# Building the adjacency rows on GpSimd straight from key and threshold, with the ScalarE sign pass kept for its row count

A Trainium2 kernel in raw Bass, reviewed for correctness before it was run.

## The reference

~~~python
import numpy as np
import jax
import jax.numpy as jnp
def _softmax(x, axis=-1):
    return jax.nn.softmax(x, axis=axis)
def _gelu(x):
    return jax.nn.gelu(x, approximate=True)
def _silu(x):
    return jax.nn.silu(x)
def _sigmoid(x):
    return jax.nn.sigmoid(x)
def _layernorm(x, axis=-1, eps=1e-05):
    m = jnp.mean(x, axis=axis, keepdims=True)
    v = jnp.var(x, axis=axis, keepdims=True)
    return (x - m) / jnp.sqrt(v + eps)
def _scatter_add(tgt, idx, src, axis=0):
    return tgt.at[idx].add(src)
def _segment_sum(src, seg, n):
    return jax.ops.segment_sum(src, seg, n)
kernel_name = 'mk_conv_preact_d1_conv_nchw256_r2_ec796a'
def setup_inputs(seed: int=0):
    np.random.seed(seed)
    _w = jnp.asarray
    def _rec_inputs():
        import jax
        import jax.numpy as jnp
        _gk = jax.random.key(seed)
        x = -0.0002928 + 1 * jax.random.normal(jax.random.fold_in(_gk, 1), (4, 128, 32, 32), jnp.float32)
        return x
    x = _rec_inputs()
    def _L0_conv_setup():
        import jax, jax.numpy as jnp
        import numpy as np
        THRESHOLD = 10.0
        K = 24
        EPS = 1e-09
        BN_EPS = 1e-05
        key = jax.random.key(seed)
        k0, k1, k2, k3 = jax.random.split(key, 4)
        B, C, H, W = (4, 128, 32, 32)
        x = jax.random.normal(k0, (B, C, H, W), jnp.float32)
        fc_w = jax.random.normal(k1, (C, C), jnp.float32) * (1.0 / np.sqrt(C))
        fc_b = jax.random.normal(k2, (C,), jnp.float32) * 0.01
        dist_w = jax.random.normal(k3, (32, C), jnp.float32) * (1.0 / np.sqrt(C))
        bn_gamma = jnp.ones((C,), jnp.float32)
        bn_beta = jnp.zeros((C,), jnp.float32)
        return {'x': x, 'fc_w': fc_w, 'fc_b': fc_b, 'dist_w': dist_w, 'bn_gamma': bn_gamma, 'bn_beta': bn_beta}
    _L0_conv_all = _L0_conv_setup()
    _L0_conv_in = {k: v for k, v in _L0_conv_all.items() if k in ('fc_w', 'fc_b', 'dist_w', 'bn_gamma', 'bn_beta')}
    del _L0_conv_all
    return {'x': x, 'L0_conv_fc_w': _L0_conv_in['fc_w'], 'L0_conv_fc_b': _L0_conv_in['fc_b'], 'L0_conv_dist_w': _L0_conv_in['dist_w'], 'L0_conv_bn_gamma': _L0_conv_in['bn_gamma'], 'L0_conv_bn_beta': _L0_conv_in['bn_beta']}
def reference(x, L0_conv_fc_w, L0_conv_fc_b, L0_conv_dist_w, L0_conv_bn_gamma, L0_conv_bn_beta):
    import jax
    import jax.numpy as jnp
    def _L0_conv_ref(x, fc_w, fc_b, dist_w, bn_gamma, bn_beta):
        import jax, jax.numpy as jnp
        import numpy as np
        THRESHOLD = 10.0
        K = 24
        EPS = 1e-09
        BN_EPS = 1e-05
        B, C, H, W = x.shape
        N = H * W
        x_flat = x.reshape(B, C, N).transpose(0, 2, 1)
        emb = jnp.einsum('bnc,ec->bne', x_flat, dist_w)
        sq = jnp.sum(emb * emb, axis=-1)
        d2 = sq[:, :, None] + sq[:, None, :] - 2.0 * jnp.einsum('bne,bme->bnm', emb, emb)
        dist = jnp.sqrt(jnp.clip(d2, 0.0))
        _, idx = jax.lax.top_k(-dist, K)
        bi = jnp.arange(B)[:, None, None]
        ni = jnp.arange(N)[None, :, None]
        knn_mask = jnp.zeros((B, N, N), bool).at[bi, ni, idx].set(True)
        adj = knn_mask & (dist <= THRESHOLD)
        adj = adj | jnp.eye(N, dtype=bool)[None]
        adj_f = adj.astype(x.dtype)
        X_lin = x_flat @ fc_w.T + fc_b
        Dv = jnp.clip(jnp.sum(adj_f, axis=2), EPS, None)
        De = jnp.clip(jnp.sum(adj_f, axis=1), EPS, None)
        H_De_inv = adj_f / De[:, None, :]
        S = H_De_inv @ adj_f.transpose(0, 2, 1) / Dv[:, :, None]
        out_flat = S @ X_lin + x_flat
        out = out_flat.transpose(0, 2, 1).reshape(B, C, H, W)
        mean = jnp.mean(out, axis=(0, 2, 3))
        var = jnp.var(out, axis=(0, 2, 3))
        o = (out - mean[None, :, None, None]) * jax.lax.rsqrt(var[None, :, None, None] + BN_EPS)
        o = o * bn_gamma[None, :, None, None] + bn_beta[None, :, None, None]
        return o * jax.nn.sigmoid(o)
    def _gn(v, G=32, eps=1e-05):
        B_, C_, H_, W_ = v.shape
        g = v.reshape(B_, G, C_ // G, H_, W_)
        m = jnp.mean(g, axis=(2, 3, 4), keepdims=True)
        s = jnp.var(g, axis=(2, 3, 4), keepdims=True)
        return ((g - m) / jnp.sqrt(s + eps)).reshape(v.shape)
    def _ln_c(v, eps=1e-06):
        m = jnp.mean(v, axis=1, keepdims=True)
        s = jnp.var(v, axis=1, keepdims=True)
        return (v - m) / jnp.sqrt(s + eps)
    def _ln_t(v, eps=1e-05):
        m = jnp.mean(v, axis=-1, keepdims=True)
        s = jnp.var(v, axis=-1, keepdims=True)
        return (v - m) / jnp.sqrt(s + eps)
    def _to_tokens(v):
        B_, C_, H_, W_ = v.shape
        return v.reshape(B_, C_, H_ * W_).transpose(0, 2, 1)
    def _from_tokens(t, like):
        B_, C_, H_, W_ = like.shape
        return t.transpose(0, 2, 1).reshape(B_, C_, H_, W_)
    x = x + _L0_conv_ref(_gn(x), L0_conv_fc_w, L0_conv_fc_b, L0_conv_dist_w, L0_conv_bn_gamma, L0_conv_bn_beta)
    return x
_drawn_inputs = setup_inputs
def setup_inputs(seed=0):
    import zlib
    import numpy as np
    out = dict(_drawn_inputs(seed))
    spreads = {'L0_conv_bn_gamma': (1.0, 0.2), 'L0_conv_bn_beta': (0.0, 0.1)}
    factors = {}
    for name, (base, spread) in spreads.items():
        noise = np.random.default_rng([zlib.crc32(name.encode()), seed]).standard_normal(out[name].shape)
        drawn = base * np.exp(spread * noise) if base else spread * noise
        out[name] = jnp.asarray(drawn.astype(out[name].dtype))
    for name, factor in factors.items():
        out[name] = (out[name] * factor).astype(out[name].dtype)
    return out
~~~

## The kernel before

This version passed the check below.

Parts that the change does not touch are left out, as marked.

~~~python
from contextlib import ExitStack
import concourse.bass as bass
from concourse import mybir
from concourse.alu_op_type import AluOpType as ALU
import numpy as np
ACT = mybir.ActivationFunctionType
AX = mybir.AxisListType
F32 = mybir.dt.float32
BF16 = mybir.dt.bfloat16
I32 = mybir.dt.int32
P = 128
B, C, N, E = 4, 128, 1024, 32
TILES = N // P
ALL = B * TILES
HALF = N // 2
TH = TILES // 2
PIECES = 3
NEAREST = 24
CHUNK = 64
CHUNKS = N // CHUNK
GROUP = 4
GN_EPS, BN_EPS, DEG_EPS = 1e-5, 1e-5, 1e-9
assert GN_EPS == BN_EPS
KEYS = 8
HS = TILES
SIGNS = 3
THRS = 4
FLAGS = 4
XBUFS = 3
LAG = 3
AHEAD = 4
T_STEP = LAG + 1
EMB_STEPS = {0: 1, 5: 2, 10: 3}
X_STEPS = {3: [(1, 0)], 4: [(1, 1)], 8: [(2, 0)], 9: [(2, 1)], 18: [(3, 0), (3, 1)]}
T_BLOCKS = HALF // (C + 1)
T_BANKS = -(-TILES // T_BLOCKS)
ROWS = E + 2
SECOND = P // 2
LAST_IN = -float(np.nextafter(np.float32(100), np.float32(200))) / 2
FIRST_OUT = -float(np.nextafter(np.float32(-2 * LAST_IN), np.float32(200))) / 2
FULL = N - 2 * NEAREST
UNDER = P * FULL - 0.5
UNDER_BITS = int(np.float32(UNDER).view(np.int32))
KEY_SCALE = float(np.nextafter(np.float32(1), np.float32(0)))
SELF_NOISE = 2.0 ** -11
SELF_MOST = 49.0
LOWEST = -3.0e38
HIGHEST = -1.0e-20
C_GROUP, C_IDENT, C_SQ, C_LR = 0, P, 2 * P, 3 * P
C_ONE = C_LR + 4
C_END = C_ONE + 1
def constants():
    c = np.zeros((P, C_END), np.float32)
    c[:, C_GROUP:C_GROUP + P] = np.kron(np.eye(P // GROUP), np.full((GROUP, GROUP), 1.0 / GROUP))
    c[:, C_IDENT:C_IDENT + P] = np.eye(P)
    c[:, C_ONE] = 1.0
    for row in (0, SECOND):
        for copy in (0, SECOND):
            c[row:row + E, C_SQ + copy + E:C_SQ + copy + E + 2] = -0.5
        c[row:row + E, C_LR] = c[row:row + E, C_LR + 2] = 1.0
        c[row + E, C_LR + 1] = c[row + E + 1, C_LR] = 1.0
        c[row + E, C_LR + 2] = c[row + E + 1, C_LR + 3] = 1.0
    return c
def halves():
    return [(h, slice(h * HALF, (h + 1) * HALF)) for h in range(2)]
def build(nc, x, fc_wT, fc_b, dist_wide, gamma, beta, const, norm_rows, inv_rows, out):
    ctx = ExitStack()
    with ctx:
        def sb(name, shape, dt=F32):
            return ctx.enter_context(nc.sbuf_tensor(name, shape, dt))
        def ps(name, shape, dt=F32):
            return ctx.enter_context(nc.psum_tensor(name, shape, dt))
        def sem(name):
            return ctx.enter_context(nc.semaphore(name))
        x_sb = sb("x_sb", [P, B, N])
        xn = sb("xn", [P, B, N])
        y = xn
        cst = sb("cst", [P, C_END])
        wT = sb("wT", [P, C])
        dW = sb("dW", [P, P])
        gb = sb("gb", [P, 2])
        bias = sb("bias", [P, 1])
        ident_b = sb("ident_b", [P, P], BF16)
        gn_stats = sb("gn_stats", [P, B, 2, 6])
        gn_mv = sb("gn_mv", [P, B, 2])
        gn_dm = sb("gn_dm", [P, B])
        gn_q = sb("gn_q", [P, B])
        gn_nm = sb("gn_nm", [P, B])
        gn_sd = sb("gn_sd", [P, B])
        gn_rs = sb("gn_rs", [P, B])
        eps_col = sb("eps_col", [P, 1])
        warm = sb("warm", [P, 1])
        filler = sb("filler", [P, HALF], BF16)
        esq = sb("esq", [P, N])
        left = sb("left", [P, 2, N])
        right = sb("right", [P, 2, N])
        nsq = sb("nsq", [P, B, TILES])
        vast = sb("vast", [P, TILES])
        noise = sb("noise", [P, B, TILES])
        x32 = sb("x32", [P, N])
        xr32 = sb("xr32", [P, N])
        xp = sb("xp", [P, XBUFS, TILES, PIECES * C + 1], BF16)
        key = sb("key", [P, KEYS, N])
        cand = sb("cand", [P, 2, CHUNKS, 8])
        cwork = sb("cwork", [P, 2, CHUNKS * 8])
        top = sb("top", [P, 3, 8])
        thr = sb("thr", [P, THRS])
        low = sb("low", [P, THRS])
        least = sb("least", [P, 1])
        work = sb("work", [P, N])
        sign = sb("sign", [P, SIGNS, N], BF16)
        H = sb("H", [P, HS, N], BF16)
        HT = sb("HT", [P, 2, TILES, N], BF16)
        cs = sb("cs", [P, B, TILES])
        picked = sb("picked", [P, 1])
        rdv = sb("rdv", [P, B, TILES])
        rde = sb("rde", [P, TILES])
        t32 = sb("t32", [P, N])
        tr32 = sb("tr32", [P, N])
        tp = sb("tp", [P, 2, PIECES, N], BF16)
        dvb = sb("dvb", [P, 2, N])
        prod = sb("prod", [P, 2, HALF])
        bn_st = sb("bn_st", [P, B * 2 + 1, 6])
        bn_mv = sb("bn_mv", [P, 2])
        centre = sb("centre", [P, 2])
        bn_s = sb("bn_s", [P, 4])
        pg = ps("pg", [P, 2, HALF])
        pt = ps("pt", [P, T_BANKS, HALF])
        po = ps("po", [P, 2, HALF])
        misc = ps("misc", [P, HALF])
        names = ("const_in d_in w_in x_in0 x_in1 x_in23 out_done setup ones_cols gstat gmean gdm gvar l_first gsd gscale "
                 "xn0_ready xn_ready filled drained po_filled po_drained e_sq n_filled l0_made l_made r_made norm_out norm_in "
                 "x_hi x_res x_mid "
                 "x_lo limited signed lowered flagged flag_read clipped noise_made key_used h_ready h_used t_scaled t_hi t_res "
                 "t_mid t_lo rdv_ready rdv_out dvb_in spread dvb_made o_ready o_used y_ready step slow_step stats_done bn_sd "
                 "bn_affine silu_done summed filler_set").split()
        s = {n: sem("s_" + n) for n in names}
        ht_in = [sem(f"s_ht_in{t}") for t in range(TILES)]
        def x_cols(b, t, q, wide=C):
            at = q * C + (q > 0)
            return xp[:, b % XBUFS, t, at:at + wide]
        T_GROUPS = [[(0, 3), (3, 1)], [(4, 2), (6, 2)]]
        def flag_at(k):
            row = k % FLAGS * (P // FLAGS)
            return misc[row:row + 1, 0:1]
        def least_at(k):
            row = k % FLAGS * (P // FLAGS)
            return least[row:row + 1, 0:1]
        g_sums = [misc, misc, pt[:, 0, :]]
        block = ctx.enter_context(nc.Block())
        first_pairs = [("key", 0, t) for t in range(AHEAD)]
        def pairs_of_step(b, t):
            got = []
            k = b * TILES + t + AHEAD
            if k < ALL:
                got.append(("key", k // TILES, k % TILES))
            if (B - 1, 0) in X_STEPS.get(b * TILES + t, []):
                got.append(("x", B - 1, 0))
            return got
        pair = {f: p for p, f in enumerate(first_pairs + [f for b in range(B) for t in range(TILES)
                                                           for f in pairs_of_step(b, t)])}
        po_pair = {("emb", 0): 0, ("x", 0): 1, ("emb", 1): 2, ("x", 1): 3, ("emb", 2): 4, ("x", 2): 5, ("emb", 3): 6}
        def x_bank(b, h):
            return (po if ("x", b) in po_pair else pg)[:, h, :]
        GATHER = {}
        for b in range(1, B):
            for t in range(T_STEP, TILES):
                GATHER[b, t] = (b - 1, (12, 14, 14, 8)[t - T_STEP] if b == B - 1 else 8)
            if b + 1 < B:
                GATHER[b + 1, 0] = GATHER[b + 1, 1] = (b - 1, 8)
        RELEASE = {k: [k - LAG] if k >= LAG else [] for k in range(ALL)}
        RELEASE.update({ALL - 3: [ALL - 6, ALL - 5], ALL - 2: [ALL - 4, ALL - 3], ALL - 1: [ALL - 2], ALL: [ALL - 1]})
        def parts(b):
            return [(0, HALF), (HALF, 3 * HALF // 2), (3 * HALF // 2, N)] if b == B - 1 else [(0, HALF), (HALF, N)]
        def out_bank(b, i):
            a, z = parts(b)[i]
            return (pt if b == B - 1 else po)[:, i, 0:z - a]
        SILUS = [(b, a, z) for b in range(B) for a, z in ([(0, HALF), (HALF, N)] if b == 0 else
                                                          parts(b) if b == B - 1 else [(0, N)])]
        SUMS = [(b, a, z) for b in range(B) for a, z in parts(b)]
        def silus_before(b, z):
            return 1 + [sb == b and sa < z <= sz for sb, sa, sz in SILUS].index(True)
        @block.sync
        def _(sp):
            sp.dma_start(x_sb[:, 0, 0:HALF], x[0, :, 0:HALF]).then_inc(s["x_in0"], 16)
            sp.dma_start(cst[:, :], const).then_inc(s["const_in"], 16)
            sp.wait_ge(s["x_in0"], 32)
            sp.dma_start(x_sb[:, 1, :], x[1]).then_inc(s["x_in1"], 16)
# ... lines 189 to 207 left out
            def transpose(b, t):
# ... lines 209 to 211 left out
                sp.wait_ge(s["h_ready"], k + 1)
                sp.dma_start_transpose(HT[:, b % 2, :, t * P:(t + 1) * P], H[:, k % HS, :])\
                    .then_inc(ht_in[t], 16)
            norms_out(0)
            norms_in(0)
# ... lines 217 to 235 left out
        def _(pe):
# ... lines 237 to 279 left out
            def fill_key(b, t):
                p = pair["key", b, t]
                for h, cols in halves():
                    if t == 0:
# ... lines 284 to 299 left out
            def flag(k):
                pe.wait_ge(s["lowered"], k + 1)
                if k >= FLAGS:
                    pe.wait_ge(s["flag_read"], k - FLAGS + 1)
                pe.matmul(flag_at(k), low[:, k % THRS:k % THRS + 1], cst[:, C_ONE:C_ONE + 1], start=True,
                          stop=True).then_inc(s["flagged"], 1)
            def scatter(k):
# ... lines 307 to 315 left out
                for j in range(TILES):
                    lhs = H[:, k % HS, j * P:(j + 1) * P]
                    at = j % T_BLOCKS * (C + 1)
                    for q in range(PIECES):
                        wide = C + 1 if q == 0 else C
                        mm = pe.matmul(pt[:, j // T_BLOCKS, at:at + wide], lhs, x_cols(b, t, q, wide),
                                       start=(t == 0 and j % T_BLOCKS == 0 and q == 0),
                                       stop=(t == TILES - 1 and q == PIECES - 1), skip_group_check=True)
                mm.then_inc(s["h_used"], 1)
            gathered = [0] * B
            def gather_order(b):
# ... lines 327 to 330 left out
            def gather(b, n):
                for i in range(gathered[b], gathered[b] + n):
                    (part, q), j = gather_order(b)[i // TILES], i % TILES
                    a, z = parts(b)[part]
                    if i == 0:
                        for t in range(TILES):
                            pe.wait_ge(ht_in[t], 16 * (b + 1))
                    if q == 0 and j == 0 and b == 0:
                        pe.wait_ge(s["po_drained"], 2 * po_pair["emb", B - 1] + part + 1)
# ... lines 340 to 405 left out
                        gather(*GATHER[b, t])
                    if k < LAG:
                        keep_busy(3)
            flag(ALL - 1)
            scatter(ALL - 2)
            scatter(ALL - 1)
            spread_inverse(B - 1)
            gather(B - 1, len(parts(B - 1)) * PIECES * TILES)
        @block.scalar
        def _(act):
            act.dma_start(x_sb[:, 0, HALF:N], x[0, :, HALF:N]).then_inc(s["x_in0"], 16)
            act.dma_start(dW[:, :], dist_wide).then_inc(s["d_in"], 16)
            act.dma_start(wT[:, :], fc_wT).then_inc(s["w_in"], 16)
            act.dma_start(bias[:, :], fc_b).then_inc(s["w_in"], 16)
            act.dma_start(gb[:, 0:1], gamma).then_inc(s["w_in"], 16)
            act.dma_start(gb[:, 1:2], beta).then_inc(s["w_in"], 16)
            act.wait_ge(s["setup"], 1)
            act.activation(warm[:, :], eps_col[:, :], ACT.Sqrt)
            def group_sd(k, a, z):
                act.wait_ge(s["gvar"], k + 1)
                act.activation(gn_sd[:, a:z], g_sums[k][:, B:B + z - a], ACT.Sqrt, bias=eps_col[:, :]).then_inc(s["gsd"], 1)
            def squares(b):
                for h, cols in halves():
                    act.wait_ge(s["po_filled"], 2 * po_pair["emb", b] + h + 1)
                    act.activation(esq[:, cols], po[:, h, :], ACT.Square).then_inc(s["e_sq"], 1)
            def copy_left(b, rows, a, z):
                return act.activation(left[rows, b % 2, a:z], po[rows, a // HALF, a % HALF:a % HALF + z - a],
                                      ACT.Identity, scale=cst[rows, C_LR:C_LR + 1], bias=cst[rows, C_LR + 1:C_LR + 2])
            def first_operands():
                act.wait_ge(s["n_filled"], 1)
                copy_left(0, slice(SECOND, P), 0, HALF).then_inc(s["l0_made"], 1)
                act.wait_ge(s["l_first"], 1)
                copy_left(0, slice(0, SECOND), P, HALF).then_inc(s["l0_made"], 1)
            def first_operands_end():
                act.wait_ge(s["n_filled"], 2)
                act.wait_ge(s["r_made"], 2)
                copy_left(0, slice(0, P), HALF, N).then_inc(s["l0_made"], 1)
                for h in range(2):
                    act.wait_ge(s["l0_made"], 2 + h)
                    act.sem_inc(s["po_drained"], 1)
            def operands(b, h):
                cols = slice(h * HALF, (h + 1) * HALF)
                act.wait_ge(s["n_filled"], 2 * b + h + 1)
                if b > 1:
                    act.wait_ge(s["norm_out"], 16 * b)
                copy_left(b, slice(0, P), h * HALF, (h + 1) * HALF).then_inc(s["l_made"], 1)
                act.activation(right[:, b % 2, cols], po[:, h, :], ACT.Identity, scale=cst[:, C_LR + 2:C_LR + 3],
                               bias=cst[:, C_LR + 3:C_LR + 4]).then_inc(s["r_made"], 1)
                act.wait_ge(s["l_made"], 2 * (b - 1) + h + 1)
                act.wait_ge(s["r_made"], 2 * b + h + 1)
                act.sem_inc(s["po_drained"], 1)
            def drain_x(b, h):
                cols = slice(h * HALF, (h + 1) * HALF)
                if ("x", b) in po_pair:
                    act.wait_ge(s["po_filled"], 2 * po_pair["x", b] + h + 1)
                else:
                    act.wait_ge(s["filled"], 2 * pair["x", b, 0] + h + 1)
                if b > 0:
                    act.wait_ge(s["x_lo"], 2 * (b - 1) + h + 1)
                if b >= XBUFS:
                    act.wait_ge(s["h_used"], TILES * (b - XBUFS + 1))
                act.activation(x32[:, cols], x_bank(b, h), ACT.Copy).then_inc(s["x_hi"], 1)
                act.wait_ge(s["x_hi"], 4 * b + 2 * h + 1)
                act.sem_inc(s["po_drained" if ("x", b) in po_pair else "drained"], 1)
                act.activation(x_cols(b, slice(h * TH, (h + 1) * TH), 0),
                               x32[:, cols].rearrange("p (t c) -> p t c", c=C), ACT.Copy).then_inc(s["x_hi"], 1)
            def drain_key(b, t):
                p = pair["key", b, t]
                k = b * TILES + t
                for h, cols in halves():
                    act.wait_ge(s["filled"], 2 * p + h + 1)
                    if h == 0 and k >= KEYS:
                        act.wait_ge(s["key_used"], k - KEYS + 1)
                    act.activation(key[:, k % KEYS, cols], pg[:, h, :], ACT.Copy).then_inc(s["drained"], 1)
            def mark(k):
                b, t = divmod(k, TILES)
                act.wait_ge(s["limited"], k + 1)
                if k >= SIGNS:
                    act.wait_ge(s["clipped"], k - SIGNS + 1)
                act.activation(sign[:, k % SIGNS, :], key[:, k % KEYS, :], ACT.Sign, scale=-KEY_SCALE,
                               bias=thr[:, k % THRS:k % THRS + 1], accum_out=cs[:, b, t:t + 1]).then_inc(s["signed"], 1)
            def t_high(b):
                for h, cols in halves():
                    act.wait_ge(s["t_scaled"], 2 * b + h + 1)
                    if h == 0 and b > 1:
                        act.wait_ge(s["o_ready"], 2 * (b - 1))
                    act.activation(tp[:, b % 2, 0, cols], t32[:, cols], ACT.Copy).then_inc(s["t_hi"], 1)
            def t_middle(b):
                for h, cols in halves():
                    act.wait_ge(s["t_res"], 2 * b + h + 1)
                    act.activation(tp[:, b % 2, 1, cols], tr32[:, cols], ACT.Copy).then_inc(s["t_mid"], 1)
            def spread_copy(b):
                for h, cols in halves():
                    act.wait_ge(s["spread"], h + 1)
                    act.activation(dvb[:, b % 2, cols], pg[:, h, :], ACT.Copy).then_inc(s["dvb_made"], 1)
            group_sd(0, 0, 1)
            squares(0)
            first_operands()
            drain_key(0, 0)
            group_sd(1, 1, 2)
            drain_key(0, 1)
            first_operands_end()
            drain_key(0, 2)
            for h in range(2):
                drain_x(0, h)
            drain_key(0, 3)
            for b in range(B):
                for t in range(TILES):
                    k = b * TILES + t
                    if k > 0:
                        mark(k - 1)
                    if k == 2:
                        group_sd(2, 2, B)
                    if k - 2 in EMB_STEPS:
                        operands(EMB_STEPS[k - 2], 1)
                    if b > 0 and t == T_STEP:
                        t_high(b - 1)
                    if b > 0 and t == T_STEP + 1:
                        t_middle(b - 1)
                    if k + AHEAD < ALL:
                        drain_key((k + AHEAD) // TILES, (k + AHEAD) % TILES)
                    if k in EMB_STEPS:
                        squares(EMB_STEPS[k])
                    if k - 1 in EMB_STEPS:
                        operands(EMB_STEPS[k - 1], 0)
                    for bb, h in X_STEPS.get(k, []):
                        drain_x(bb, h)
            mark(ALL - 1)
            t_high(B - 1)
            t_middle(B - 1)
            spread_copy(B - 1)
            act.wait_ge(s["stats_done"], 1)
            act.activation(bn_s[:, 0:1], bn_mv[:, 1:2], ACT.Sqrt, bias=eps_col[:, :]).then_inc(s["bn_sd"], 1)
            act.wait_ge(s["bn_affine"], 2)
            for b, a, z in SILUS:
                act.activation(y[:, b, a:z], y[:, b, a:z], ACT.Silu, scale=bn_s[:, 2:3],
                               bias=bn_s[:, 3:4]).then_inc(s["silu_done"], 1)
        @block.gpsimd
        def _(pool):
            pool.memset(filler[:, :], 1.0).then_inc(s["filler_set"], 1)
            pool.memset(eps_col[:, :], GN_EPS).then_inc(s["setup"], 1)
            def normalise(b):
                pool.tensor_scalar(xn[:, b, :], x_sb[:, b, :], gn_nm[:, b:b + 1], gn_rs[:, b:b + 1],
                                   ALU.add, ALU.mult).then_inc(s["xn_ready"], 1)
            def x_tiles(a, h):
                return a[:, h * HALF:(h + 1) * HALF].rearrange("p (t c) -> p t c", c=C)
            def x_piece(b, h, q):
                return x_cols(b, slice(h * TH, (h + 1) * TH), q)
            def x_pieces(b, h):
                pool.wait_ge(s["x_hi"], 4 * b + 2 * h + 2)
                pool.tensor_tensor(x_tiles(xr32, h), x_tiles(x32, h), x_piece(b, h, 0), ALU.subtract)\
                    .then_inc(s["x_res"], 1)
                pool.wait_ge(s["x_res"], 2 * b + h + 1)
                pool.tensor_copy(x_piece(b, h, 1), x_tiles(xr32, h)).then_inc(s["x_mid"], 1)
                pool.wait_ge(s["x_mid"], 2 * b + h + 1)
                pool.tensor_tensor(x_piece(b, h, 2), x_tiles(xr32, h), x_piece(b, h, 1), ALU.subtract)\
                    .then_inc(s["x_lo"], 1)
            def t_residual(b):
                for h, cols in halves():
                    pool.wait_ge(s["t_hi"], 2 * b + h + 1)
                    pool.tensor_tensor(tr32[:, cols], t32[:, cols], tp[:, b % 2, 0, cols], ALU.subtract)\
                        .then_inc(s["t_res"], 1)
            def t_low(b):
                for h, cols in halves():
                    pool.wait_ge(s["t_mid"], 2 * b + h + 1)
                    pool.tensor_tensor(tp[:, b % 2, 2, cols], tr32[:, cols], tp[:, b % 2, 1, cols], ALU.subtract)\
                        .then_inc(s["t_lo"], 1)
            def residual(b, h):
                pool.wait_ge(s["o_used"], 2 * b + h + 1)
                pool.tensor_tensor(y[:, b, h * HALF:(h + 1) * HALF], prod[:, h, :], xn[:, b, h * HALF:(h + 1) * HALF],
                                   ALU.add).then_inc(s["y_ready"], 1)
            def adjacency(k):
                b, t = divmod(k, TILES)
                pool.wait_ge(s["signed"], k + 1)
                if k >= THRS:
                    pool.wait_ge(s["flagged"], k - THRS + 1)
                pool.tensor_scalar(low[:, k % THRS:k % THRS + 1], cs[:, b, t:t + 1], float(FULL), -float(N), ALU.min,
                                   ALU.max).then_inc(s["lowered"], 1)
                if k >= HS:
                    pool.wait_ge(s["h_used"], k - HS + 1)
                    pool.wait_ge(ht_in[k % HS], 16 * (k // HS))
                pool.tensor_scalar(H[:, k % HS, :], sign[:, k % SIGNS, :], -1.0, -0.5, ALU.add, ALU.mult)\
                    .then_inc(s["clipped"], 1)
            def self_noise(b):
                pool.wait_ge(s["norm_in"], 16 * (b + 1))
                if b > 0:
                    pool.wait_ge(s["noise_made"], 3 * b)
                pool.tensor_scalar(vast[:, :], nsq[:, b, :], -SELF_MOST / SELF_NOISE, LOWEST, ALU.is_lt, ALU.mult)\
                    .then_inc(s["noise_made"], 1)
                pool.tensor_scalar(noise[:, b, :], nsq[:, b, :], SELF_NOISE, HIGHEST, ALU.mult, ALU.min)\
                    .then_inc(s["noise_made"], 1)
                pool.wait_ge(s["noise_made"], 3 * b + 2)
                pool.tensor_tensor(noise[:, b, :], noise[:, b, :], vast[:, :], ALU.add).then_inc(s["noise_made"], 1)
            self_noise(0)
            pool.wait_ge(s["gscale"], 2)
            pool.wait_ge(s["x_in1"], 16)
            normalise(1)
            x_pieces(0, 0)
            pool.wait_ge(s["const_in"], 16)
            pool.tensor_copy(ident_b[:, :], cst[:, C_IDENT:C_IDENT + P]).then_inc(s["setup"], 1)
            for b in range(B):
                for t in range(TILES):
                    k = b * TILES + t
                    if k > 0:
                        adjacency(k - 1)
                    if k == 1:
                        x_pieces(0, 1)
                    if k == 3:
                        pool.wait_ge(s["gscale"], 3)
                        pool.wait_ge(s["x_in23"], 16)
                        normalise(2)
                    if k == 4:
                        normalise(3)
                    if t == TILES - 2 and b + 1 < B:
                        self_noise(b + 1)
                    for i, (bb, h) in enumerate(X_STEPS.get(k - 1, [])):
                        if i == 0:
                            x_pieces(bb, h)
                    if b == B - 2 and t == TILES - 1:
                        x_pieces(B - 1, 1)
                    if b > 0 and t == T_STEP:
                        t_residual(b - 1)
                    if b > 0 and t == T_STEP + 1:
                        t_low(b - 1)
                    if b > 1 and t == 2:
                        residual(b - 2, 0)
                    if b > 1 and t == T_STEP + 2:
                        residual(b - 2, 1)
            adjacency(ALL - 1)
            for h in range(2):
                residual(B - 2, h)
        @block.vector
        def _(dve):
            chain = [0]
            def signal(ins):
                chain[0] += 1
                ins.then_inc(s["step"], 1)
                return chain[0]
            def link(ins):
                dve.wait_ge(s["step"], signal(ins))
            def group_stats(a, z):
                for b in range(a, z):
                    for h in range(2):
                        ins = dve.bn_stats(gn_stats[:, b, h, :], x_sb[:, b, h * HALF:(h + 1) * HALF])
                return signal(ins)
            def group_moments(a, z):
                for b in range(a, z):
                    ins = dve.bn_aggr(gn_mv[:, b, :], gn_stats[:, b, :, :])
                ins.then_inc(s["gstat"], 1)
            def group_scale(k, a, z):
                dve.wait_ge(s["gmean"], k + 1)
                moved = signal(dve.tensor_tensor(gn_dm[:, a:z], gn_mv[:, a:z, 0], g_sums[k][:, 0:z - a], ALU.subtract))
                signal(dve.tensor_scalar(gn_nm[:, a:z], g_sums[k][:, 0:z - a], -1.0, None, ALU.mult))
                dve.wait_ge(s["step"], moved)
                for b in range(a, z):
                    ins = dve.scalar_tensor_tensor(gn_q[:, b:b + 1], gn_dm[:, b:b + 1], gn_dm[:, b:b + 1],
                                                   gn_mv[:, b:b + 1, 1], ALU.mult, ALU.add)
                ins.then_inc(s["gdm"], 1)
            def group_inverse(k, a, z):
                dve.wait_ge(s["gsd"], k + 1)
                dve.reciprocal(gn_rs[:, a:z], gn_sd[:, a:z]).then_inc(s["gscale"], 1)
            def candidates(k, chunks):
                if 0 in chunks:
                    dve.wait_ge(s["drained"], 2 * pair["key", k // TILES, k % TILES] + (1 if k == 0 else 2))
                for c in chunks:
                    if k == 0 and c == CHUNKS // 2:
                        dve.wait_ge(s["drained"], 2 * pair["key", 0, 0] + 2)
                    ins = dve.max(cand[:, k % 2, c, :], key[:, k % KEYS, c * CHUNK:(c + 1) * CHUNK])
                if CHUNKS - 1 in chunks:
                    signal(ins)
            def limit(k):
# ... lines 677 to 692 left out
                if t == 0:
                    dve.wait_ge(s["noise_made"], 3 * (b + 1))
                dve.tensor_scalar(thr[:, k % THRS:k % THRS + 1], top[:, 2, 7:8], LAST_IN, noise[:, b, t:t + 1],
                                  ALU.max, ALU.min).then_inc(s["limited"], 1)
                for kk in RELEASE[k]:
                    read_flag(kk)
# ... lines 699 to 702 left out
            def release(k):
                dve.wait_ge(s["flag_read"], k + 1)
                dve.wait_ge(s["clipped"], k + 1)
                under = dve.value_load(least_at(k).bitcast(I32))
                with dve.If(under < UNDER_BITS):
# ... lines 708 to 712 left out
            def pick(k):
                b, t = divmod(k, TILES)
                keyc = key[:, k % KEYS, :]
                steps = [0]
                def then(ins):
# ... lines 718 to 722 left out
                for r in range(3):
                    then(dve.max(top[:, r, :], src))
                    then(dve.match_replace(work[:, :], top[:, r, :], src, FIRST_OUT))
                    src = work[:, :]
                then(dve.tensor_tensor(H[:, k % HS, :], keyc, work[:, :], ALU.is_gt))
                blk = H[:, k % HS, t * P:(t + 1) * P]
                then(dve.tensor_tensor(blk, blk, ident_b[:, :], ALU.max))
                then(dve.tensor_reduce(picked[:, :], H[:, k % HS, :], AX.X, ALU.add))
                then(dve.tensor_scalar(cs[:, b, t:t + 1], picked[:, :], -2.0, float(N), ALU.mult, ALU.add))
                dve.sem_clear(s["slow_step"])
            def scale_t(b):
                dve.wait_ge(s["h_used"], TILES * (b + 1))
                if b > 0:
                    dve.wait_ge(s["t_lo"], 2 * b)
                full = TILES // T_BLOCKS
                for js, banks, n in ((slice(0, full * T_BLOCKS), slice(0, full), T_BLOCKS),
                                     (slice(full * T_BLOCKS, TILES), slice(full, T_BANKS), TILES - full * T_BLOCKS)):
                    cols = pt[:, banks, C:n * (C + 1):C + 1]
                    ins = dve.tensor_scalar(rde[:, js].rearrange("p (a n) -> p a n", n=n), cols, DEG_EPS, None, ALU.max)
                link(ins)
                link(dve.reciprocal(rde[:, :], rde[:, :]))
                for h, groups in enumerate(T_GROUPS):
                    for j, n in groups:
                        blocks = pt[:, j // T_BLOCKS, j % T_BLOCKS * (C + 1):(j % T_BLOCKS + n) * (C + 1)]
                        ins = dve.tensor_tensor(t32[:, j * C:(j + n) * C].rearrange("p (j c) -> p j c", c=C),
                                                blocks.rearrange("p (j c) -> p j c", c=C + 1)[:, :, 0:C],
                                                rde[:, j:j + n].unsqueeze(2).to_broadcast([P, n, C]), ALU.mult)
                    ins.then_inc(s["t_scaled"], 1)
            def split_last_t(b):
# ... lines 752 to 759 left out
            def invert_dv(b):
                link(dve.tensor_scalar(rdv[:, b, :], cs[:, b, :], -0.5, N / 2, ALU.mult, ALU.add))
                link(dve.tensor_scalar(rdv[:, b, :], rdv[:, b, :], DEG_EPS, None, ALU.max))
                dve.reciprocal(rdv[:, b, :], rdv[:, b, :]).then_inc(s["rdv_ready"], 1)
            def out_part(b, i):
# ... lines 765 to 772 left out
                dve.tensor_tensor(prod[:, a // HALF, a % HALF:a % HALF + z - a],
                                  out_bank(b, i), dvb[:, b % 2, a:z], ALU.mult)\
                    .then_inc(s["o_used"], 1)
            def y_stats(b, h):
# ... lines 777 to 785 left out
            for h, cols in halves():
                dve.tensor_scalar(xn[:, 0, cols], x_sb[:, 0, cols], gn_nm[:, 0:1], gn_rs[:, 0:1], ALU.add, ALU.mult)\
                    .then_inc(s["xn0_ready"], 1)
            dve.wait_ge(s["x_in1"], 16)
            dve.wait_ge(s["step"], group_stats(1, 2))
            group_moments(1, 2)
            for h, cols in halves():
                rows = slice(h * SECOND, (h + 1) * SECOND)
                dve.wait_ge(s["n_filled"], h + 1)
                dve.tensor_scalar(right[rows, 0, cols], po[rows, h, :], cst[rows, C_LR + 2:C_LR + 3],
                                  cst[rows, C_LR + 3:C_LR + 4], ALU.mult, ALU.add).then_inc(s["r_made"], 1)
                if h == 0:
                    dve.tensor_scalar(left[rows, 0, 0:P], po[rows, h, 0:P], cst[rows, C_LR:C_LR + 1],
                                      cst[rows, C_LR + 1:C_LR + 2], ALU.mult, ALU.add).then_inc(s["l_first"], 1)
            group_scale(1, 1, 2)
            dve.wait_ge(s["x_in23"], 16)
# ... lines 802 to 838 left out
            for i, (a, z) in enumerate(parts(B - 1)):
                out_part(B - 1, i)
                dve.wait_ge(s["o_used"], 2 * (B - 1) + i + 1)
                link(dve.tensor_tensor(y[:, B - 1, a:z], prod[:, a // HALF, a % HALF:a % HALF + z - a],
                                       xn[:, B - 1, a:z], ALU.add))
                ins = dve.bn_stats(bn_st[:, 2 * (B - 1) + i, :], y[:, B - 1, a:z])
            link(ins)
            dve.bn_aggr(bn_mv[:, :], bn_st[:, :, :]).then_inc(s["stats_done"], 1)
            dve.wait_ge(s["w_in"], 16 * 4)
            dve.wait_ge(s["stats_done"], 1)
            link(dve.tensor_tensor(centre[:, 0:1], bn_mv[:, 0:1], bias[:, :], ALU.add))
            link(dve.tensor_tensor(centre[:, 1:2], bias[:, :], centre[:, 0:1], ALU.subtract))
            link(dve.tensor_tensor(centre[:, 0:1], centre[:, 1:2], gb[:, 0:1], ALU.mult))
            dve.wait_ge(s["bn_sd"], 1)
            link(dve.reciprocal(bn_s[:, 1:2], bn_s[:, 0:1]))
            dve.tensor_tensor(bn_s[:, 2:3], bn_s[:, 1:2], gb[:, 0:1], ALU.mult).then_inc(s["bn_affine"], 1)
            dve.scalar_tensor_tensor(bn_s[:, 3:4], centre[:, 0:1], bn_s[:, 1:2], gb[:, 1:2], ALU.mult, ALU.add)\
                .then_inc(s["bn_affine"], 1)
            for b, a, z in SUMS:
                dve.wait_ge(s["silu_done"], silus_before(b, z))
                dve.tensor_tensor(y[:, b, a:z], y[:, b, a:z], x_sb[:, b, a:z], ALU.add).then_inc(s["summed"], 1)
def kernel(x, L0_conv_fc_w, L0_conv_fc_b, L0_conv_dist_w, L0_conv_bn_gamma, L0_conv_bn_beta):
    import concourse.bacc as bacc
# ... lines 862 to 875 left out
    args = [nc.dram_tensor(k, a.shape, mybir.dt.from_np(a.dtype), kind="ExternalInput").ap()
            for k, a in arrays.items()]
    out = nc.dram_tensor("out", (B, C, N), F32, kind="ExternalOutput").ap()
    norm_rows = nc.dram_tensor("norm_rows", (B, N), F32, kind="Internal").ap()
    inv_rows = nc.dram_tensor("inv_rows", (B, N), F32, kind="Internal").ap()
# ... lines 881 to 884 left out
~~~

## The change

The 0/1 adjacency tile H no longer waits for the ScalarE sign pass. GpSimd compares the key row with the row's threshold and writes H directly, while ScalarE runs Sign in parallel only for the accumulated count in `cs`. The elementwise sign result becomes a dump buffer, so its ring of three and the ScalarE wait on `clipped` go away. The compare is issued before the count is clamped into `low`, so H is ready sooner.

~~~diff
--- before.py
+++ after.py
@@ -22,9 +22,8 @@
 GN_EPS, BN_EPS, DEG_EPS = 1e-5, 1e-5, 1e-9
 assert GN_EPS == BN_EPS
 KEYS = 8
 HS = TILES
-SIGNS = 3
 THRS = 4
 FLAGS = 4
 XBUFS = 3
 LAG = 3
@@ -107,9 +106,9 @@
         thr = sb("thr", [P, THRS])
         low = sb("low", [P, THRS])
         least = sb("least", [P, 1])
         work = sb("work", [P, N])
-        sign = sb("sign", [P, SIGNS, N], BF16)
+        sign = sb("sign", [P, N], BF16)
         H = sb("H", [P, HS, N], BF16)
         HT = sb("HT", [P, 2, TILES, N], BF16)
         cs = sb("cs", [P, B, TILES])
         picked = sb("picked", [P, 1])
@@ -479,11 +478,9 @@
                     act.activation(key[:, k % KEYS, cols], pg[:, h, :], ACT.Copy).then_inc(s["drained"], 1)
             def mark(k):
                 b, t = divmod(k, TILES)
                 act.wait_ge(s["limited"], k + 1)
-                if k >= SIGNS:
-                    act.wait_ge(s["clipped"], k - SIGNS + 1)
-                act.activation(sign[:, k % SIGNS, :], key[:, k % KEYS, :], ACT.Sign, scale=-KEY_SCALE,
+                act.activation(sign[:, :], key[:, k % KEYS, :], ACT.Sign, scale=-KEY_SCALE,
                                bias=thr[:, k % THRS:k % THRS + 1], accum_out=cs[:, b, t:t + 1]).then_inc(s["signed"], 1)
             def t_high(b):
                 for h, cols in halves():
                     act.wait_ge(s["t_scaled"], 2 * b + h + 1)
@@ -575,18 +572,19 @@
                 pool.tensor_tensor(y[:, b, h * HALF:(h + 1) * HALF], prod[:, h, :], xn[:, b, h * HALF:(h + 1) * HALF],
                                    ALU.add).then_inc(s["y_ready"], 1)
             def adjacency(k):
                 b, t = divmod(k, TILES)
+                pool.wait_ge(s["limited"], k + 1)
+                if k >= HS:
+                    pool.wait_ge(s["h_used"], k - HS + 1)
+                    pool.wait_ge(ht_in[k % HS], 16 * (k // HS))
+                pool.tensor_scalar(H[:, k % HS, :], key[:, k % KEYS, :], thr[:, k % THRS:k % THRS + 1], None, ALU.is_ge)\
+                    .then_inc(s["clipped"], 1)
                 pool.wait_ge(s["signed"], k + 1)
                 if k >= THRS:
                     pool.wait_ge(s["flagged"], k - THRS + 1)
                 pool.tensor_scalar(low[:, k % THRS:k % THRS + 1], cs[:, b, t:t + 1], float(FULL), -float(N), ALU.min,
                                    ALU.max).then_inc(s["lowered"], 1)
-                if k >= HS:
-                    pool.wait_ge(s["h_used"], k - HS + 1)
-                    pool.wait_ge(ht_in[k % HS], 16 * (k // HS))
-                pool.tensor_scalar(H[:, k % HS, :], sign[:, k % SIGNS, :], -1.0, -0.5, ALU.add, ALU.mult)\
-                    .then_inc(s["clipped"], 1)
             def self_noise(b):
                 pool.wait_ge(s["norm_in"], 16 * (b + 1))
                 if b > 0:
                     pool.wait_ge(s["noise_made"], 3 * b)
~~~

## The check

The check is the build for the chip, then a run in the instruction-level simulator with its race detector on. The run must end, and the outputs must be finite and agree with the reference within bounds. The ways it can end:

A. it passes
B. a data race: two accesses to the same memory (SBUF, PSUM or DRAM) that nothing orders, a PSUM bank conflict among them
C. a semaphore race: a wait that different increments can meet, or an increment or clear that is not ordered with a wait and can change what the wait sees
D. deadlock or hang: instructions wait on each other for ever, whether the build finds the cycle, the simulator stops, or the run times out
E. NaN or inf turns up in an output or on the way
F. wrong values: finite, but they differ from the reference by more than the check allows
G. a read of memory that was never written or still holds another tile's data, or an access out of bounds
H. the build refuses the kernel: no space, an operand or instruction that the hardware rules do not allow, or a check of the builder such as low-precision accumulation
I. the chip stops the program with an error

## The review, before the run

**`sign`, the least trusted place.** `sign = sb("sign", [P, N], BF16)` is now written by every `mark(k)` and read by nobody.
- `mark(k)` waits only on `limited`. That chain proves mark(k-4) finished: release(k-4), then flagged, lowered and signed. It proves nothing about mark(k-1), so no semaphore separates consecutive full-tile writes.
- All 32 writes come from ScalarE, a strict FIFO, and no value is consumed. Neither order nor content can reach an output.
- The kernel already credits in-order completion on one engine: `candidates` signals only its last `max`. PE also writes `pt` repeatedly with no wait between matmuls.
- The remaining risk is a detector that demands a semaphore for write-after-write on one engine. `self_noise` waits on its own `noise_made` before rewriting `vast`, so the author has been careful there.

**`key` slots.** GpSimd is a new reader.
- Write to read: `candidates(k)` waits `drained` for both halves before `limit(k)` raises `limited`, and GpSimd waits `limited` k+1.
- Read to overwrite: `drain_key(k+8)` waits `key_used` k+1. The increment is not shown, but it must follow `pick(k)`, which reads the same slot. `release(k)` waits `clipped` k+1 before that, and `clipped` is now raised by the very instruction that reads `key`.

**`thr` ring of 4.** GpSimd is a new reader here too.
- limit(k) rewrites the slot of k-4. RELEASE[k-1] is [k-4] until the last tiles, where releases only come earlier, so `read_flag(k-4)` precedes it. That implies lowered(k-4), which implies signed(k-4), so ScalarE has finished reading.
- The compare is issued before `lowered` on GpSimd and raises `clipped`, which `release(k-4)` waits for. Safe from k = 4, since RELEASE[3] = [0].

**`cs`, `low`, flags.** The `low` instruction still follows `signed` k+1 and flagged(k-4). `clipped` no longer implies `signed`, but `release` also waits `flag_read`, which comes through flagged, lowered and signed. The write of `cs` in `pick` therefore remains ordered.

**`H` slots.** The waits `h_used` k-7 and `ht_in[k % HS]` at 16*(k//8) are unchanged and still precede the write. `release` waits `clipped` before `pick` touches H, and `h_ready` follows.

**Deadlock.** lowered(k) now sits behind scatter(k-8) and transpose(k-8).
- Those need release(k-8) and flag(k-8), which precede flag(k) on PE by several steps.
- The HT reuse for batch b-1 needs gather(b-3), whose last share is at step (b-1, 1), more than six steps before adjacency of (b, 0). There is no cycle.

**Lost ScalarE wait.** Other ScalarE writes do not depend on `clipped`. `drain_key` uses `key_used`, `drain_x` uses `x_lo` and `h_used`, and `t_high` uses `o_ready`.

**Numerics.**
- `thr` is at most HIGHEST = -1e-20 after the min with `noise`, so it is always negative.
- Sign of `-KEY_SCALE*key + thr` gives -1 at key == thr, because KEY_SCALE is just below 1. `is_ge` gives 1 there, so count and mask agree.
- A sign of exactly 0 just below the threshold lowers `cs` by one. At worst that sends the tile to `pick`, which rebuilds H.
- The compare writes exact 1 and 0 in bf16.

**Build.**
- `tensor_scalar` with `None` as second scalar already appears on VectorE.
- GpSimd already takes pointer scalars in `normalise`, a comparison in `self_noise`, and float32 to bf16 output in `x_pieces`.
- SBUF use shrinks by 4 KiB per partition, and no PSUM operand reaches GpSimd.

**Semaphores.** `limited` has one incrementer and gains a second waiter. `clipped` still counts one per tile, 32 in all, and loses one waiter. Nothing clears either.

Chances: A 0.60, B 0.30, C 0.01, D 0.03, E 0.01, F 0.02, G 0.01, H 0.02, I 0.00.

Forecast: A

## The result

The version failed with a data race.

~~~text
RaceCondition: Single-core race (core 0)
WRITE(sign) without proper synchronization with prior op WRITE(sign) which is Activation instruction #52, but this WRITE is only synchronized with Activation instructions through #50.
Prior Instruction I-1751 : ACT Activation wait:S[s_limited]>=5 out=[dt.bfloat16@sign_set:[[1024, 128], [1, 1024]], dt.float32@cs_set+4:[[32, 128], [1, 1]]] in=[dt.float32@key_set+4096:[[8192, 128], [1, 1024]], dt.float32@thr_set:[[4, 128], [1, 1]], -0.9999999403953552, 0] func=ActivationFunctionType.Sign  update:S[s_signed]++1
Current Instruction I-1762 : ACT Activation wait:S[s_limited]>=6 out=[dt.bfloat16@sign_set:[[1024, 128], [1, 1024]], dt.float32@cs_set+5:[[32, 128], [1, 1]]] in=[dt.float32@key_set+5120:[[8192, 128], [1, 1024]], dt.float32@thr_set+1:[[4, 128], [1, 1]], -0.9999999403953552, 0] func=ActivationFunctionType.Sign  update:S[s_signed]++1
~~~

## The repair

A later version passed the same check. Against the failing version:

~~~diff
--- before.py
+++ after.py
@@ -17,18 +17,19 @@
 PIECES = 3
 NEAREST = 24
 CHUNK = 64
 CHUNKS = N // CHUNK
 GROUP = 4
 GN_EPS, BN_EPS, DEG_EPS = 1e-5, 1e-5, 1e-9
 assert GN_EPS == BN_EPS
 KEYS = 8
 HS = TILES
+SIGNS = 2
 THRS = 4
 FLAGS = 4
 XBUFS = 3
 LAG = 3
 AHEAD = 4
 T_STEP = LAG + 1
 EMB_STEPS = {0: 1, 5: 2, 10: 3}
 X_STEPS = {3: [(1, 0)], 4: [(1, 1)], 8: [(2, 0)], 9: [(2, 1)], 18: [(3, 0), (3, 1)]}
 T_BLOCKS = HALF // (C + 1)
@@ -101,19 +102,19 @@
         xp = sb("xp", [P, XBUFS, TILES, PIECES * C + 1], BF16)
         key = sb("key", [P, KEYS, N])
         cand = sb("cand", [P, 2, CHUNKS, 8])
         cwork = sb("cwork", [P, 2, CHUNKS * 8])
         top = sb("top", [P, 3, 8])
         thr = sb("thr", [P, THRS])
         low = sb("low", [P, THRS])
         least = sb("least", [P, 1])
         work = sb("work", [P, N])
-        sign = sb("sign", [P, N], BF16)
+        sign = sb("sign", [P, SIGNS, N], BF16)
         H = sb("H", [P, HS, N], BF16)
         HT = sb("HT", [P, 2, TILES, N], BF16)
         cs = sb("cs", [P, B, TILES])
         picked = sb("picked", [P, 1])
         rdv = sb("rdv", [P, B, TILES])
         rde = sb("rde", [P, TILES])
         t32 = sb("t32", [P, N])
         tr32 = sb("tr32", [P, N])
         tp = sb("tp", [P, 2, PIECES, N], BF16)
@@ -473,19 +474,21 @@
                 k = b * TILES + t
                 for h, cols in halves():
                     act.wait_ge(s["filled"], 2 * p + h + 1)
                     if h == 0 and k >= KEYS:
                         act.wait_ge(s["key_used"], k - KEYS + 1)
                     act.activation(key[:, k % KEYS, cols], pg[:, h, :], ACT.Copy).then_inc(s["drained"], 1)
             def mark(k):
                 b, t = divmod(k, TILES)
                 act.wait_ge(s["limited"], k + 1)
-                act.activation(sign[:, :], key[:, k % KEYS, :], ACT.Sign, scale=-KEY_SCALE,
+                if k >= SIGNS:
+                    act.wait_ge(s["signed"], k - SIGNS + 1)
+                act.activation(sign[:, k % SIGNS, :], key[:, k % KEYS, :], ACT.Sign, scale=-KEY_SCALE,
                                bias=thr[:, k % THRS:k % THRS + 1], accum_out=cs[:, b, t:t + 1]).then_inc(s["signed"], 1)
             def t_high(b):
                 for h, cols in halves():
                     act.wait_ge(s["t_scaled"], 2 * b + h + 1)
                     if h == 0 and b > 1:
                         act.wait_ge(s["o_ready"], 2 * (b - 1))
                     act.activation(tp[:, b % 2, 0, cols], t32[:, cols], ACT.Copy).then_inc(s["t_hi"], 1)
             def t_middle(b):
                 for h, cols in halves():
~~~

## Which parts matter

Each of these was run through the same check:

- only the part of the repair at lines 26 to 26 (from `THRS = 4`) of the failing version: failed with a data race, as before
- the repair without its part at lines 110 to 110 (from `sign = sb("sign", [P, N], BF16)`) of the failing version: was refused by the build ("IndexError: too many indices for AP: access pattern is 2-dimensional, but 3 were indexed /   line 882, in kernel: build(nc, *args, norm_rows, inv_rows, out) /   line 414, in build: @block.scalar")
- the repair without its part at lines 482 to 482 (from `act.activation(sign[:, :], key[:, k % KEYS, :], ACT.Sign, scale=-KEY_S`) of the failing version: was refused by the build ("AssertionError: activation free size mismatch: AP[0] has 2048 elements per partition, AP[1] has 1024 elements per partition /   line 880, in kernel: build(nc, *args, norm_rows, inv_rows, out) /   line 414, in build: @block.scalar")

## Why

**The fault.** The change makes `sign` one tile, `sign = sb("sign", [P, N], BF16)`, and has every `mark(k)` write all of it with `act.activation(sign[:, :], ...)`. In the same edit it deletes `act.wait_ge(s["clipped"], k - SIGNS + 1)`. In the old version that wait ordered each reuse of a slot: GpSimd raised `clipped` after it read `sign`, and it read only after `signed`. Afterwards the only wait in `mark(k)` is `act.wait_ge(s["limited"], k + 1)`.

**Which trips clash.** The message shows waits on `s_limited` of 5 and 6 and outputs at `cs_set+4` and `cs_set+5`. The pair is therefore mark(4) and mark(5), issued in loop steps k = 5 and k = 6.

**Why not sooner.** In steps 1 to 4, ScalarE happens to wait on its own later work after each mark:
- Step 1, after mark(0): `operands(1, 0)` waits `r_made` >= 3. The first two increments come from VectorE and the third from this ScalarE call.
- Step 2, after mark(1): `operands(1, 1)` waits `r_made` >= 4.
- Step 3, after mark(2): `drain_x(1, 0)` waits `x_hi` >= 5, its own first increment.
- Step 4, after mark(3): `drain_x(1, 1)` waits `x_hi` >= 7, likewise.

Each wait shows that the mark before it has finished. Step 5 issues mark(4), then `drain_key` for tile 9 and `squares(2)`. These wait on `filled`, `key_used` >= 2 and `po_filled`, and none of them stands for the completion of mark(4) or of later ScalarE work; part of the PE code behind them is left out, but the message's "only synchronized with Activation instructions through #50" agrees. `limited` >= 6 does not help either: the newest release before `limit(5)` is RELEASE[4] = [1], which reaches back only to mark(1).

The last known completion is thus the `x32` activation of `drain_x(1, 1)`. The `x_cols` copy and mark(4) follow it. This fits "through #50" against "#52", although the tool's numbering is not printed.

**The repair.** Three pieces belong together: `SIGNS = 2`, the two-slot `sign`, and the rewritten lines in `mark` with `act.wait_ge(s["signed"], k - SIGNS + 1)`. Before mark(k), `signed` >= k-1 means mark(k-2), the previous writer of that slot, has completed. In the printed code only `mark` raises `signed`, once per tile, and the wait is on an instruction earlier in ScalarE's own stream, so it adds no deadlock. The two writes to one slot are really ordered, so the repair does more than hide the report. No computed value depended on that order, though.

**What the runs decide.** `SIGNS = 2` alone still fails with the race. Leaving out the new declaration, or the part at the activation line, breaks the build on shapes. Those two refusals show only that the ring and its indexing must change together.

**Not settled.** No run separates the wait from the ring. A single tile with a wait for `signed` >= k before mark(k), for k > 0, should also order the writes (not run). It would make each mark wait for the one just before it. A two-slot ring without the wait was not run either.

## On a chip

Nothing shown points to harm on a chip: after the change no instruction reads `sign`, and the useful output goes to a different `cs` column in each trip. The Trainium skill's tensor-engine page also calls ScalarE's queue strict FIFO. The harmlessness rests on the missing reader in the code; no chip run is shown.

## The review in hindsight

The review named the cause and the place, gave B 0.30, and still forecast A. The step that went wrong is letting a true statement settle the race question: "All 32 writes come from ScalarE, a strict FIFO, and no value is consumed. Neither order nor content can reach an output." That shows the result would be right. The race question was whether anything orders two writes to the same bytes, and the review had just said that nothing did.

Its precedents do not carry over. In `candidates` each `max` writes its own slice `cand[:, k % 2, c, :]`, so signalling the last one shows that a later completion covers earlier ones. It does not show that overlapping writes need no wait. The `pt` example concerns matmuls on another engine.

In the version that passed, ScalarE takes a wait for the reuse of a buffer in several printed places. `drain_key` waits `key_used`, `drain_x` waits `x_lo`, `t_high` waits `o_ready`, and the deleted line did the same for `sign`. ScalarE even waits on its own `x_hi` inside `drain_x`.

"no semaphore separates consecutive full-tile writes" was also too broad. Self-waits cover mark(0) to mark(3), and following them would have led to mark(4) and mark(5) as the first open pair.

## What to carry to other kernels

When a buffer loses its last reader and becomes a dump for an unwanted output, its writes still have to be ordered under this race detector, even on one engine (matmuls on PE from one row tile apart). Before deleting a wait that guarded a reader, check whether it also ordered one write after the previous write to the same bytes. A short ring with a wait on the writer's own completion semaphore passed here. Incidental self-waits can cover the first trips, so trace until a trip has none.
